# A change to a kernel

A Trainium2 kernel in raw Bass. Each change is traced through the code before it is run; then its result is given, and at the end why.

## The inputs

The reference program's inputs, by name, type and shape:

~~~text
dense_ctx: float32 [512, 16]
ids: int32 [512, 27]
tbl_0: float32 [1250, 128]
tbl_1: float32 [1000, 128]
tbl_2: float32 [12500, 128]
tbl_3: float32 [1250, 128]
tbl_4: float32 [125000, 128]
tbl_5: float32 [1000, 128]
tbl_6: float32 [12500, 128]
tbl_7: float32 [1000, 128]
tbl_8: float32 [1000, 128]
tbl_9: float32 [1250, 128]
tbl_10: float32 [1000, 128]
tbl_11: float32 [12500, 128]
tbl_12: float32 [12500, 128]
tbl_13: float32 [12500, 128]
tbl_14: float32 [12500, 128]
tbl_15: float32 [1250, 128]
tbl_16: float32 [1000, 128]
tbl_17: float32 [1000, 128]
tbl_18: float32 [1250, 128]
tbl_19: float32 [12500, 128]
tbl_20: float32 [12500, 128]
tbl_21: float32 [1250, 128]
tbl_22: float32 [1250, 128]
tbl_23: float32 [1250, 128]
tbl_24: float32 [1250, 128]
tbl_25: float32 [1000, 128]
tbl_26: float32 [1250, 128]
W_top1: float32 [367, 512]
b_top1: float32 [512]
W_top2: float32 [512, 256]
b_top2: float32 [256]
W_top3: float32 [256, 1]
~~~

## The kernel

This version passes the check below.

~~~python
from contextlib import ExitStack
import concourse.bass as bass
import concourse.mybir as mybir
import numpy as np
FP32 = mybir.dt.float32
FP32R = mybir.dt.float32r
INT32 = mybir.dt.int32
INT16 = mybir.dt.int16
ALU = mybir.AluOpType
ACT = mybir.ActivationFunctionType
P = 128
BATCH = 512
DIM = 128
ROWS = [1250, 1000, 12500, 1250, 125000, 1000, 12500, 1000, 1000, 1250, 1000, 12500, 12500, 12500,
        12500, 1250, 1000, 1000, 1250, 12500, 12500, 1250, 1250, 1250, 1250, 1000, 1250]
NF = len(ROWS)
DENSE = 16
H1, H2 = 512, 256
TILES = BATCH // P
NS = 10
SMALLEST = sorted(range(NF), key=lambda f: (ROWS[f], f))[:NS]
FULL = 4
SELECTED = SMALLEST[:2] + SMALLEST[8:] + SMALLEST[2:8]
LOOKED_UP = [f for f in range(NF) if f not in SELECTED]
SLOTS = LOOKED_UP + SELECTED
NL = len(LOOKED_UP)
CHUNKS = [-(-ROWS[f] // P) for f in SELECTED]
MAX_CHUNKS = max(CHUNKS)
SIZES = sorted(set(CHUNKS))
TABLE_SLOTS = NS - FULL
SLOT_CHUNKS = [max(CHUNKS[r::TABLE_SLOTS]) for r in range(TABLE_SLOTS)]
SLOT_AT = [sum(SLOT_CHUNKS[:r]) * DIM for r in range(TABLE_SLOTS + 1)]
PART = BATCH // 2
UNITS = [((k,), 0, BATCH) for k in range(FULL)]
UNITS += [((k, k + 1), h * PART, PART) for h in range(2) for k in range(FULL, NS, 2)]
NU = len(UNITS)
EARLY_UNITS = FULL + (NS - FULL) // 2
UNIT_PIECES = [[(k, c) for k in tables for c in range(0, CHUNKS[k], BATCH // count)]
               for tables, _, count in UNITS]
FIRST_PIECE = [sum(map(len, UNIT_PIECES[:u])) for u in range(NU + 1)]
ACT_PIECES = 2
DVE_PIECES = [FIRST_PIECE[u] + p for u in range(NU) for p in range(len(UNIT_PIECES[u]) - ACT_PIECES)]
DISTANCES = [sum(ACT_PIECES * BATCH // count for *_, count in UNITS[:u]) for u in range(NU + 1)]
FIRST_DVE = [FIRST_PIECE[u] - ACT_PIECES * u for u in range(NU + 1)]
FIRST_UNIT = [min(u for u in range(NU) if k in UNITS[u][0]) for k in range(NS)]
STEPS = [2] + [1] * (NS - 1)
STEPS_BY = [sum(STEPS[:k]) for k in range(NS + 1)]
PER_BANK = 4
NG = -(-NL // PER_BANK)
LOOKUP_GROUPS = [list(range(g * NL // NG, (g + 1) * NL // NG)) for g in range(NG)]
QUAD = 32
SIDE = P // QUAD
GROUPS = P // SIDE
HALF = GROUPS // 2
PARTS = 4
WIDTH = 4
def pack_plan():
    steps, pairs = [], []
    blocks = range(1, NF, WIDTH)
    for b0 in blocks:
        rows = min(WIDTH, NF - b0)
        steps.append(("rectangle", b0, rows, b0))
        pairs += [(a, b) for b in range(b0, b0 + rows) for a in range(b0)]
    for r in range(1, WIDTH):
        inner = [b0 for b0 in blocks if b0 + r < NF]
        steps.append(("triangles", r, len(inner), r))
        pairs += [(b0 + x, b0 + r) for b0 in inner for x in range(r)]
    return steps, pairs
def pair_view(square, kind, at, count, width):
    if kind == "rectangle":
        rows = square[:, at * QUAD:(at + count) * QUAD].rearrange("p (r x) -> p r x", x=QUAD)
        return rows[:, :, 0:width]
    diagonal = WIDTH * (QUAD + 1)
    first = (1 + at) * QUAD + 1
    rows = square[:, first:first + diagonal * count].rearrange("p (i y) -> p i y", y=diagonal)
    return rows[:, :, 0:width]
PACKING, PAIRS = pack_plan()
NPAIRS = NF * (NF - 1) // 2
FEATURES = NPAIRS + DENSE
K1 = -(-FEATURES // P)
K2, K3 = H1 // P, H2 // P
WRITTEN = [sum(count * width for *_, count, width in PACKING[:n]) for n in range(len(PACKING) + 1)]
PACKED_BY = [min(n for n, w in enumerate(WRITTEN) if w >= min((k + 1) * P, NPAIRS)) for k in range(K1)]
ROOM = WIDTH * (QUAD + 1) * -(-NF // WIDTH) + 2 * QUAD + 1
ONEHOT_RING = 8
ACT_RING = 2
RAW_RING = 4
ROWS_RING = 8
WARM_UP = 14
IDS_PIECES = [(0, 1), (1, 2), (2, FULL), (FULL, NS)]
IDS_PIECE = [n for n, (a, b) in enumerate(IDS_PIECES) for _ in range(a, b)]
UNIT_LOOKUPS = [1, 0, 1, 1, 1, 1, 2]
def feature_rows():
    at = []
    for a, b in PAIRS:
        i, j = sorted((SLOTS[a], SLOTS[b]))
        at.append(j * (j - 1) // 2 + i)
    return at + list(range(NPAIRS, FEATURES))
def schedule():
    lookups = [(t, g) for t in range(TILES) for g in range(NG)]
    order = []
    def transpose(n=1):
        for _ in range(n):
            order.append(("transpose", *lookups.pop(0)))
    def select(u, first=0, last=None):
        order.append(("select", u, first, len(UNIT_PIECES[u]) if last is None else last))
    def steps(t, *names):
        for name, *which in names:
            order.append((name, t, *which))
    def gram(t, *parts):
        order.extend(("gram", t, part) for part in parts)
    def split_for(u):
        order.extend(("split", k) for k in range(NS) if FIRST_UNIT[k] == u)
    def make(u):
        order.append(("make", u))
    make(0)
    split_for(0)
    split_for(1)
    make(1)
    split_for(2)
    for u in range(EARLY_UNITS):
        split_for(u + 3)
        select(u)
        if u + 2 <= EARLY_UNITS:
            make(u + 2)
        transpose(UNIT_LOOKUPS[u])
    a, b, c = range(EARLY_UNITS, NU)
    gram(0, 0)
    select(a, 0, 2)
    gram(0, 1)
    select(a, 2, 4)
    gram(0, 2)
    select(a, 4, 6)
    make(b)
    gram(0, 3)
    steps(0, ("pack",))
    select(a, 6)
    transpose()
    select(b)
    steps(0, ("features",))
    transpose(2)
    steps(0, ("layer1", 0), ("layer1", 1))
    gram(1, 0)
    steps(0, ("layer2", 0))
    gram(1, 1)
    steps(0, ("layer2", 1))
    transpose()
    gram(1, 2)
    steps(0, ("layer3",))
    make(c)
    gram(1, 3)
    steps(1, ("pack",))
    transpose()
    select(c)
    transpose(len(lookups) - NG)
    steps(1, ("features",))
    gram(2, 0)
    steps(1, ("layer1", 0))
    gram(2, 1)
    steps(1, ("layer1", 1))
    gram(2, 2)
    transpose()
    steps(1, ("layer2", 0))
    gram(2, 3)
    steps(2, ("pack",))
    steps(1, ("layer2", 1))
    transpose()
    steps(1, ("layer3",))
    transpose(len(lookups))
    gram(3, 0)
    steps(2, ("features",))
    gram(3, 1)
    steps(2, ("layer1", 0))
    gram(3, 2)
    steps(2, ("layer1", 1))
    gram(3, 3)
    steps(3, ("pack",))
    steps(2, ("layer2", 0), ("layer2", 1), ("layer3",))
    order.append(("warm", 4))
    steps(3, ("features",))
    order.append(("warm", 2))
    steps(3, ("layer1", 0), ("layer1", 1), ("layer2", 0), ("layer2", 1), ("layer3",))
    return order
SCHEDULE = schedule()
def tower(nc, dense, ids, ids_rows, tables, w1, b1, w2, b2, w3, out):
    with ExitStack() as ctx:
        def sb(name, shape, dt=FP32):
            return ctx.enter_context(nc.sbuf_tensor(name, shape, dt))
        def ps(name, shape):
            return ctx.enter_context(nc.psum_tensor(name, shape, FP32))
        def sem(name):
            return ctx.enter_context(nc.semaphore(name))
        ids_sb = sb("ids_sb", [P, TILES, NF], INT32)
        rows_sb = sb("rows_sb", [P, ROWS_RING, PER_BANK, DIM])
        embT = sb("embT", [P, TILES, P * NF + QUAD - NF])
        identity = sb("identity", [P, P])
        feats = sb("feats", [P, TILES, K1 * P])
        w3_sb = sb("w3_sb", [P, K3])
        b1_sb = sb("b1_sb", [P, K2])
        b2_sb = sb("b2_sb", [P, K3])
        ids_all = sb("ids_all", [P, NS, BATCH], INT16)
        raw = sb("raw", [P, RAW_RING, MAX_CHUNKS * DIM])
        hi = sb("hi", [P, SLOT_AT[-1]], FP32R)
        lo = sb("lo", [P, SLOT_AT[-1]], FP32R)
        onehot = sb("onehot", [P, ONEHOT_RING, BATCH], FP32R)
        onehot_act = sb("onehot_act", [P, ACT_RING, ACT_PIECES * BATCH], FP32R)
        number_i = sb("number_i", [P, len(SIZES), MAX_CHUNKS], INT32)
        number = sb("number", [P, len(SIZES), MAX_CHUNKS])
        minus = sb("minus", [P, len(SIZES), MAX_CHUNKS])
        w1_sb = sb("w1_sb", [P, K1, H1])
        w2_sb = sb("w2_sb", [P, K2, H2])
        sums = sb("sums", [P, NF, GROUPS])
        square = sb("square", [P, ROOM])
        featsT = sb("featsT", [P, K1 * P])
        h1T = sb("h1T", [P, K2 * P])
        h2T = sb("h2T", [P, K3 * P])
        y_sb = sb("y_sb", [1, BATCH])
        rowsT = ps("rowsT", [P, 2, BATCH])
        picked = ps("picked", [P, 2, BATCH])
        gram = ps("gram", [P, 2, BATCH])
        mlp = ps("mlp", [P, 2, BATCH])
        ids_in = sem("ids_in")
        gathered = [[sem(f"gathered_{t}_{g}") for g in range(NG)] for t in range(TILES)]
        table_in = [sem(f"table_in_{r}") for r in range(RAW_RING)]
        ids_all_in = [sem(f"ids_all_in_{n}") for n in range(len(IDS_PIECES))]
        small_in = sem("small_in")
        w1_in = sem("w1_in")
        w2_in = sem("w2_in")
        dense_in = sem("dense_in")
        out_done = sem("out_done")
        setup = sem("setup")
        number_done = sem("number_done")
        negated = sem("negated")
        pad_done = sem("pad_done")
        hi_done = sem("hi_done")
        lo_done = sem("lo_done")
        onehot_done = sem("onehot_done")
        distance_done = sem("distance_done")
        onehot_act_done = sem("onehot_act_done")
        piece_used = sem("piece_used")
        transposed = sem("transposed")
        lookups_read = sem("lookups_read")
        selected_read = sem("selected_read")
        gram_full = sem("gram_full")
        sums_act = sem("sums_act")
        sums_dve = sem("sums_dve")
        square_done = sem("square_done")
        packed = sem("packed")
        featsT_full = sem("featsT_full")
        featsT_done = sem("featsT_done")
        l1_full = sem("l1_full")
        h1_done = sem("h1_done")
        l2_full = sem("l2_full")
        h2_done = sem("h2_done")
        l3_full = sem("l3_full")
        y_done = sem("y_done")
        def samples(t):
            return embT[:, t, 0:P * NF].rearrange("p (s f) -> p s f", f=NF)
        def gram_entries(half):
            return gram[:, half, 0:NF * HALF].rearrange("p (j g) -> p j g", g=HALF)
        SETUP = len(SIZES) + 2
        def step_chunks(k, step):
            n = CHUNKS[k]
            return step * n // STEPS[k], (step + 1) * n // STEPS[k]
        def table_columns(k, first, last):
            at = SLOT_AT[k % TABLE_SLOTS]
            return slice(at + first * DIM, at + last * DIM)
        block = ctx.enter_context(nc.Block())
        @block.sync
        def _(sp):
            def load_ids(n):
                first, last = IDS_PIECES[n]
                sp.dma_start(ids_all[:, first:last, :],
                             ids_rows[first:last, :].unsqueeze(0).broadcast_to([P, last - first, BATCH])
                             ).then_inc(ids_all_in[n], 16)
            def load_table(k):
                n = CHUNKS[k]
                if k >= 2:
                    sp.wait_ge(table_in[(k - 2) % RAW_RING], 16 * ((k - 2) // RAW_RING + 1))
                if k >= RAW_RING:
                    sp.wait_ge(lo_done, STEPS_BY[k - RAW_RING + 1])
                sp.dma_start(raw[:, k % RAW_RING, 0:n * DIM],
                             tables[SELECTED[k]].rearrange("(p c) d -> p (c d)", c=n)
                             ).then_inc(table_in[k % RAW_RING], 16)
            sp.dma_start(ids_sb[:, :, :], ids).then_inc(ids_in, 16)
            load_ids(0)
            sp.wait_ge(ids_in, 16)
            load_table(0)
            load_table(1)
            load_ids(1)
            load_table(2)
            load_ids(2)
            load_table(3)
            load_table(4)
            load_ids(3)
            for k in range(5, NS):
                load_table(k)
            for dst, src in ((w3_sb, w3), (b1_sb, b1), (b2_sb, b2)):
                sp.dma_start(dst[:, :], src).then_inc(small_in, 16)
            sp.dma_start(feats[:, :, NPAIRS:FEATURES], dense.rearrange("(t p) e -> p t e", p=P)).then_inc(dense_in, 16)
            sp.dma_start(w1_sb[:, :, :], w1.rearrange("(k p) n -> p k n", p=P)).then_inc(w1_in, 16)
            sp.dma_start(w2_sb[:, :, :], w2.rearrange("(k p) n -> p k n", p=P)).then_inc(w2_in, 16)
            sp.wait_ge(y_done, TILES)
            sp.dma_start(out.rearrange("n o -> o n"), y_sb[:, :]).then_inc(out_done, 16)
            sp.wait_ge(out_done, 16)
        @block.gpsimd
        def _(pool):
            for n, chunks in enumerate(SIZES):
                pool.iota(number_i[:, n, 0:chunks], pattern=[[1, chunks]], base=0,
                          channel_multiplier=chunks).then_inc(setup, 1)
            pool.memset(identity[:, :], 0.0).then_inc(setup, 1)
            pool.wait_ge(setup, len(SIZES) + 1)
            pool.affine_select(out=identity[:, :], in_=identity[:, :], compare_op=ALU.not_equal, fill=1.0,
                               base=0, pattern=[[-1, P]], channel_multiplier=1).then_inc(setup, 1)
            pool.wait_ge(ids_in, 16)
            for t in range(TILES):
                for g, group in enumerate(LOOKUP_GROUPS):
                    n = t * NG + g
                    if n >= ROWS_RING:
                        pool.wait_ge(transposed, n - ROWS_RING + 1)
                    for x, slot in enumerate(group):
                        f = LOOKED_UP[slot]
                        pool.indirect_dma_start(
                            rows_sb[:, n % ROWS_RING, x, :], None, tables[f],
                            bass.IndirectOffsetOnAxis(ap=ids_sb[:, t, f:f + 1], axis=0),
                        ).then_inc(gathered[t][g], 16)
        @block.scalar
        def _(act):
            def split_hi(k):
                act.wait_ge(table_in[k % RAW_RING], 16 * (k // RAW_RING + 1))
                if k >= TABLE_SLOTS:
                    act.wait_ge(piece_used, FIRST_PIECE[FIRST_UNIT[k - TABLE_SLOTS] + 1])
                for step in range(STEPS[k]):
                    first, last = step_chunks(k, step)
                    act.activation(hi[:, table_columns(k, first, last)],
                                   raw[:, k % RAW_RING, first * DIM:last * DIM], ACT.Copy).then_inc(hi_done, 1)
            def read_selected(u):
                tables, first, count = UNITS[u]
                act.wait_ge(piece_used, FIRST_PIECE[u + 1])
                n = len(tables)
                slot = NL + tables[0]
                t0, t1 = first // P, (first + count) // P
                filled = embT[:, t0:t1, 0:P * NF].rearrange("p t (s f) -> p t s f", f=NF)
                if n == 1:
                    act.activation(filled[:, :, :, slot], picked[:, u % 2, :].rearrange("p (t s) -> p t s", s=P),
                                   ACT.Copy).then_inc(selected_read, 1)
                else:
                    act.activation(filled[:, :, :, slot:slot + n],
                                   picked[:, u % 2, :].rearrange("p (k t s) -> p t s k", k=n, s=P),
                                   ACT.Copy).then_inc(selected_read, 1)
            def read_lookups(t, g):
                group = LOOKUP_GROUPS[g]
                act.wait_ge(transposed, t * NG + g + 1)
                act.activation(samples(t)[:, :, group[0]:group[-1] + 1],
                               rowsT[:, (t * NG + g) % 2, 0:len(group) * P].rearrange("p (f s) -> p s f", s=P),
                               ACT.Copy).then_inc(lookups_read, 1)
            def onehots_act(u):
                tables, first, count = UNITS[u]
                r = u % ACT_RING
                act.wait_ge(ids_all_in[IDS_PIECE[tables[-1]]], 16)
                if u >= ACT_RING:
                    act.wait_ge(piece_used, FIRST_PIECE[u - ACT_RING + 1])
                for p in range(ACT_PIECES):
                    k, c = UNIT_PIECES[u][p - ACT_PIECES]
                    size = SIZES.index(CHUNKS[k])
                    for x in range(BATCH // count):
                        column = p * BATCH + x * count
                        act.activation(onehot_act[:, r, column:column + count],
                                       ids_all[:, k, first:first + count], ACT.Abs,
                                       bias=minus[:, size, c + x:c + x + 1]).then_inc(distance_done, 1)
                act.wait_ge(distance_done, DISTANCES[u + 1])
                act.activation(onehot_act[:, r, :], onehot_act[:, r, :], ACT.Relu,
                               bias=1.0, scale=-1.0).then_inc(onehot_act_done, 1)
            act.wait_ge(number_done, len(SIZES))
            for n, chunks in enumerate(SIZES):
                act.activation(minus[:, n, 0:chunks], number[:, n, 0:chunks], ACT.Copy,
                               scale=-1.0).then_inc(negated, 1)
            act.wait_ge(negated, len(SIZES))
            for step in SCHEDULE:
                if step[0] == "split":
                    split_hi(step[1])
                elif step[0] == "make":
                    onehots_act(step[1])
                elif step[0] == "select":
                    _, u, first, last = step
                    if last == len(UNIT_PIECES[u]):
                        read_selected(u)
                elif step[0] == "transpose":
                    read_lookups(step[1], step[2])
                elif step[0] == "gram":
                    _, t, part = step
                    if part == 1:
                        act.wait_ge(gram_full, 2 * t + 1)
                        if t:
                            act.wait_ge(square_done, t)
                        act.activation(sums[:, :, 0:HALF], gram_entries(0), ACT.Copy).then_inc(sums_act, 1)
                elif step[0] == "features":
                    t = step[1]
                    act.wait_ge(featsT_full, t + 1)
                    if t:
                        act.wait_ge(l1_full, 2 * t)
                    act.activation(featsT[:, :], mlp[:, 0, 0:K1 * P], ACT.Copy).then_inc(featsT_done, 1)
                elif step[0] == "layer1":
                    _, t, half = step
                    if t == 0 and half == 0:
                        act.wait_ge(small_in, 16 * 3)
                    if t and half == 0:
                        act.wait_ge(l2_full, K3 * t)
                    act.wait_ge(l1_full, 2 * t + half + 1)
                    for m in range(2 * half, 2 * half + 2):
                        act.activation(h1T[:, m * P:(m + 1) * P], mlp[:, half, (m % 2) * P:(m % 2 + 1) * P],
                                       ACT.Relu, bias=b1_sb[:, m:m + 1]).then_inc(h1_done, 1)
                elif step[0] == "layer2":
                    _, t, m = step
                    if t and m == 0:
                        act.wait_ge(l3_full, t)
                    act.wait_ge(l2_full, K3 * t + m + 1)
                    act.activation(h2T[:, m * P:(m + 1) * P], mlp[:, m, 0:P], ACT.Relu,
                                   bias=b2_sb[:, m:m + 1]).then_inc(h2_done, 1)
        @block.vector
        def _(dve):
            def split_lo(k):
                for step in range(STEPS[k]):
                    first, last = step_chunks(k, step)
                    dve.wait_ge(hi_done, STEPS_BY[k] + step + 1)
                    dve.tensor_tensor(lo[:, table_columns(k, first, last)],
                                      raw[:, k % RAW_RING, first * DIM:last * DIM],
                                      hi[:, table_columns(k, first, last)], ALU.subtract).then_inc(lo_done, 1)
            def onehots(u):
                tables, first, count = UNITS[u]
                dve.wait_ge(ids_all_in[IDS_PIECE[tables[-1]]], 16)
                for p in range(0, len(UNIT_PIECES[u]) - ACT_PIECES, 2):
                    k, c = UNIT_PIECES[u][p]
                    size = SIZES.index(CHUNKS[k])
                    n = FIRST_DVE[u] + p
                    x = 2 * BATCH // count
                    if n >= ONEHOT_RING:
                        dve.wait_ge(piece_used, DVE_PIECES[n + 1 - ONEHOT_RING] + 1)
                    r = n % ONEHOT_RING
                    columns = onehot[:, r:r + 2, :].rearrange("p r (x s) -> p (r x) s", s=count)
                    for y in range(x):
                        made = dve.tensor_scalar(columns[:, y, :], ids_all[:, k, first:first + count],
                                                 number[:, size, c + y:c + y + 1], None, ALU.is_equal)
                    made.then_inc(onehot_done, 2)
            dve.wait_ge(setup, len(SIZES))
            for n, chunks in enumerate(SIZES):
                dve.tensor_copy(number[:, n, 0:chunks], number_i[:, n, 0:chunks]).then_inc(number_done, 1)
            dve.memset(embT[:, :, P * NF:], 0.0).then_inc(pad_done, 1)
            dve.memset(feats[:, :, FEATURES:K1 * P], 0.0).then_inc(pad_done, 1)
            dve.wait_ge(number_done, len(SIZES))
            for step in SCHEDULE:
                if step[0] == "make":
                    onehots(step[1])
                elif step[0] == "split":
                    split_lo(step[1])
                elif step[0] == "gram":
                    _, t, part = step
                    if part == PARTS - 1:
                        dve.wait_ge(gram_full, 2 * t + 2)
                        if t:
                            dve.wait_ge(square_done, t)
                        dve.tensor_copy(sums[:, :, HALF:GROUPS], gram_entries(1)).then_inc(sums_dve, 1)
                elif step[0] == "pack":
                    t = step[1]
                    dve.wait_ge(sums_act, t + 1)
                    dve.wait_ge(sums_dve, t + 1)
                    if t:
                        dve.wait_ge(packed, len(PACKING) * t)
                    dve.transpose(square[:, 0:NF * QUAD], sums[:, :, :].rearrange("p j g -> p (j g)")
                                  ).then_inc(square_done, 1)
                    dve.wait_ge(square_done, t + 1)
                    for at, packing in zip(WRITTEN, PACKING):
                        count, width = packing[2:]
                        dst = feats[:, t, at:at + count * width].rearrange("p (r x) -> p r x", x=width)
                        dve.tensor_copy(dst, pair_view(square, *packing)).then_inc(packed, 1)
                elif step[0] == "layer3":
                    t = step[1]
                    dve.wait_ge(l3_full, t + 1)
                    dve.tensor_copy(y_sb[:, t * P:(t + 1) * P], mlp[0:1, 0, 0:P]).then_inc(y_done, 1)
        @block.tensor
        def _(pe):
            pe.wait_ge(setup, SETUP)
            for _ in range(WARM_UP):
                pe.matmul(rowsT[:, 1, 0:P], identity[:, :], identity[:, :], start=True, stop=True)
            for step in SCHEDULE:
                if step[0] == "select":
                    _, u, first, last = step
                    tables, _, count = UNITS[u]
                    if u >= 2 and first == 0:
                        pe.wait_ge(selected_read, u - 1)
                    for p in range(first, last):
                        k, c0 = UNIT_PIECES[u][p]
                        made_by_dve = len(UNIT_PIECES[u]) - ACT_PIECES
                        if p < made_by_dve:
                            n = FIRST_DVE[u] + p
                            pe.wait_ge(onehot_done, n + 1)
                            ones = onehot[:, n % ONEHOT_RING, :]
                        else:
                            pe.wait_ge(onehot_act_done, u + 1)
                            column = (p - made_by_dve) * BATCH
                            ones = onehot_act[:, u % ACT_RING, column:column + BATCH]
                        at = tables.index(k) * count
                        for x in range(BATCH // count):
                            c = c0 + x
                            step_of = c * STEPS[k] // CHUNKS[k]
                            new = u == FIRST_UNIT[k] and c == step_chunks(k, step_of)[0]
                            if new:
                                pe.wait_ge(hi_done, STEPS_BY[k] + step_of + 1)
                            pe.matmul(picked[:, u % 2, at:at + count], hi[:, table_columns(k, c, c + 1)],
                                      ones[:, x * count:(x + 1) * count], start=(c == 0), stop=False)
                            if new:
                                pe.wait_ge(lo_done, STEPS_BY[k] + step_of + 1)
                            final = pe.matmul(picked[:, u % 2, at:at + count], lo[:, table_columns(k, c, c + 1)],
                                              ones[:, x * count:(x + 1) * count],
                                              start=False, stop=(c == CHUNKS[k] - 1))
                        final.then_inc(piece_used, 1)
                elif step[0] == "transpose":
                    _, t, g = step
                    n = t * NG + g
                    pe.wait_ge(gathered[t][g], 16 * len(LOOKUP_GROUPS[g]))
                    if n >= 2:
                        pe.wait_ge(lookups_read, n - 1)
                    for x in range(len(LOOKUP_GROUPS[g])):
                        last = pe.transpose(rowsT[:, n % 2, x * P:(x + 1) * P],
                                            rows_sb[:, n % ROWS_RING, x, :], identity[:, :])
                    last.then_inc(transposed, 1)
                elif step[0] == "gram":
                    _, t, part = step
                    half, first = part // 2, part % 2 * HALF // 2
                    if part == 0:
                        if t == 0:
                            pe.wait_ge(pad_done, 2)
                        pe.wait_ge(selected_read, EARLY_UNITS if t < 2 else NU)
                        pe.wait_ge(lookups_read, NG * (t + 1))
                    if t and first == 0:
                        pe.wait_ge(sums_act if half == 0 else sums_dve, t)
                    for g in range(first, first + HALF // 2):
                        for q in range(SIDE):
                            at = (q * QUAD + half * HALF + g) * NF
                            last = pe.matmul(gram_entries(half)[q * QUAD:(q + 1) * QUAD, :, g],
                                             embT[:, t, at:at + QUAD], embT[:, t, at:at + NF],
                                             start=True, stop=True)
                    if first:
                        last.then_inc(gram_full, 1)
                elif step[0] == "warm":
                    pe.wait_ge(lookups_read, NG * TILES)
                    for _ in range(step[1]):
                        pe.matmul(rowsT[:, 0, 0:P], identity[:, :], identity[:, :], start=True, stop=True)
                elif step[0] == "features":
                    t = step[1]
                    if t == 0:
                        pe.wait_ge(dense_in, 16)
                    if t:
                        pe.wait_ge(y_done, t)
                    for k in range(K1):
                        pe.wait_ge(packed, len(PACKING) * t + PACKED_BY[k])
                        last = pe.transpose(mlp[:, 0, k * P:(k + 1) * P],
                                            feats[:, t, k * P:(k + 1) * P], identity[:, :])
                    last.then_inc(featsT_full, 1)
                elif step[0] == "layer1":
                    _, t, half = step
                    if t == 0 and half == 0:
                        pe.wait_ge(w1_in, 16)
                    pe.wait_ge(featsT_done, t + 1)
                    for m in range(2 * half, 2 * half + 2):
                        for k in range(K1):
                            last = pe.matmul(mlp[:, half, (m % 2) * P:(m % 2 + 1) * P], w1_sb[:, k, m * P:(m + 1) * P],
                                             featsT[:, k * P:(k + 1) * P], start=(k == 0), stop=(k == K1 - 1))
                    last.then_inc(l1_full, 1)
                elif step[0] == "layer2":
                    _, t, m = step
                    if t == 0 and m == 0:
                        pe.wait_ge(w2_in, 16)
                    for k in range(K2):
                        pe.wait_ge(h1_done, K2 * t + (K2 if m else max(k + 1, 2)))
                        last = pe.matmul(mlp[:, m, 0:P], w2_sb[:, k, m * P:(m + 1) * P],
                                         h1T[:, k * P:(k + 1) * P], start=(k == 0), stop=(k == K2 - 1))
                    last.then_inc(l2_full, 1)
                elif step[0] == "layer3":
                    t = step[1]
                    if t == 0:
                        pe.wait_ge(small_in, 16 * 3)
                    for k in range(K3):
                        pe.wait_ge(h2_done, K3 * t + k + 1)
                        last = pe.matmul(mlp[0:1, 0, 0:P], w3_sb[:, k:k + 1], h2T[:, k * P:(k + 1) * P],
                                         start=(k == 0), stop=(k == K3 - 1))
                    last.then_inc(l3_full, 1)
def kernel(**inputs):
    import concourse.bacc as bacc
    from concourse.bass_utils import run_bass_kernel_spmd
    def columns(v):
        return np.ascontiguousarray(np.asarray(v).reshape(-1, P).T)
    def table(f):
        rows = np.asarray(inputs[f"tbl_{f}"])
        if f not in SELECTED:
            return np.ascontiguousarray(rows)
        padded = np.zeros((CHUNKS[SELECTED.index(f)] * P, DIM), rows.dtype)
        padded[:ROWS[f]] = rows
        return padded
    w1 = np.asarray(inputs["W_top1"])
    w1_rows = np.zeros((K1 * P, H1), w1.dtype)
    w1_rows[:FEATURES] = w1[feature_rows()]
    ids = np.ascontiguousarray(inputs["ids"])
    arrays = {
        "in_dense": np.ascontiguousarray(inputs["dense_ctx"]),
        "in_ids": np.ascontiguousarray(ids.reshape(TILES, P, NF).transpose(1, 0, 2)),
        "in_ids_rows": np.ascontiguousarray(ids.T[SELECTED]).view(np.int16).reshape(NS, BATCH, 2)[:, :, 0].copy(),
        **{f"in_tbl_{f}": table(f) for f in range(NF)},
        "in_w1": w1_rows,
        "in_b1": columns(inputs["b_top1"]),
        "in_w2": np.ascontiguousarray(inputs["W_top2"]),
        "in_b2": columns(inputs["b_top2"]),
        "in_w3": columns(inputs["W_top3"]),
    }
    nc = bacc.Bacc("TRN2", target_bir_lowering=False, num_devices=1)
    dram = {name: nc.dram_tensor(name, a.shape, mybir.dt.from_np(a.dtype), kind="ExternalInput").ap()
            for name, a in arrays.items()}
    y = nc.dram_tensor("out_y", (BATCH, 1), FP32, kind="ExternalOutput").ap()
    tower(nc, dram["in_dense"], dram["in_ids"], dram["in_ids_rows"], [dram[f"in_tbl_{f}"] for f in range(NF)],
          dram["in_w1"], dram["in_b1"], dram["in_w2"], dram["in_b2"], dram["in_w3"], y)
    return run_bass_kernel_spmd(nc, [arrays], core_ids=[0]).results[0]["out_y"]
~~~

## The check

Each version is built for the chip and then run in the instruction-level simulator with its race detector on. The run must end, and the outputs must be finite and agree with the reference within bounds. A version can fail by a data race, a semaphore race, a deadlock, NaN or inf, wrong values, a read of memory that it has not written, or a refusal by the build. The simulator fills memory that was never written with NaN and refuses most reads of bytes that still belong to an earlier tile.

## Change 1, to the kernel above

~~~diff
--- before.py
+++ after.py
@@ -53,6 +53,10 @@
 GROUPS = P // SIDE
 HALF = GROUPS // 2
 PARTS = 4
+LAST = TILES - 1
+MIXED = NL // SIDE * SIDE
+RUN = QUAD // PARTS
+assert NL - MIXED <= PER_BANK and MIXED // SIDE == PER_BANK and NG == PARTS + 1
 WIDTH = 4
 def pack_plan():
     steps, pairs = [], []
@@ -90,6 +94,10 @@
 IDS_PIECES = [(0, 1), (1, 2), (2, FULL), (FULL, NS)]
 IDS_PIECE = [n for n, (a, b) in enumerate(IDS_PIECES) for _ in range(a, b)]
 UNIT_LOOKUPS = [1, 0, 1, 1, 1, 1, 2]
+def lookups_of(t, g):
+    if t < LAST:
+        return LOOKUP_GROUPS[g]
+    return list(range(MIXED, NL)) if g == 0 else [(g - 1, x) for x in range(MIXED // SIDE)]
 def feature_rows():
     at = []
     for a, b in PAIRS:
@@ -166,23 +174,26 @@
     steps(1, ("layer2", 1))
     transpose()
     steps(1, ("layer3",))
-    transpose(len(lookups))
     gram(3, 0)
+    transpose()
     steps(2, ("features",))
     gram(3, 1)
     steps(2, ("layer1", 0))
+    transpose()
+    steps(2, ("layer1", 1))
     gram(3, 2)
-    steps(2, ("layer1", 1))
+    transpose()
+    steps(2, ("layer2", 0))
     gram(3, 3)
     steps(3, ("pack",))
-    steps(2, ("layer2", 0), ("layer2", 1), ("layer3",))
+    steps(2, ("layer2", 1), ("layer3",))
     order.append(("warm", 4))
     steps(3, ("features",))
     order.append(("warm", 2))
     steps(3, ("layer1", 0), ("layer1", 1), ("layer2", 0), ("layer2", 1), ("layer3",))
     return order
 SCHEDULE = schedule()
-def tower(nc, dense, ids, ids_rows, tables, w1, b1, w2, b2, w3, out):
+def tower(nc, dense, ids, ids_rows, ids_mixed, first_rows, tables, mixed_tables, w1, b1, w2, b2, w3, out):
     with ExitStack() as ctx:
         def sb(name, shape, dt=FP32):
             return ctx.enter_context(nc.sbuf_tensor(name, shape, dt))
@@ -191,6 +202,7 @@
         def sem(name):
             return ctx.enter_context(nc.semaphore(name))
         ids_sb = sb("ids_sb", [P, TILES, NF], INT32)
+        mixed_sb = sb("mixed_sb", [P, 3, PARTS * MIXED // SIDE], INT32)
         rows_sb = sb("rows_sb", [P, ROWS_RING, PER_BANK, DIM])
         embT = sb("embT", [P, TILES, P * NF + QUAD - NF])
         identity = sb("identity", [P, P])
@@ -230,6 +242,8 @@
         out_done = sem("out_done")
         setup = sem("setup")
         number_done = sem("number_done")
+        mixed_in = sem("mixed_in")
+        mixed_done = sem("mixed_done")
         negated = sem("negated")
         pad_done = sem("pad_done")
         hi_done = sem("hi_done")
@@ -256,8 +270,13 @@
         y_done = sem("y_done")
         def samples(t):
             return embT[:, t, 0:P * NF].rearrange("p (s f) -> p s f", f=NF)
+        def part_samples(i):
+            return embT[:, LAST, 0:P * NF].rearrange("p (q i k f) -> p f q i k", i=PARTS, k=RUN, f=NF
+                                                     )[:, 0:MIXED, :, i, :]
         def gram_entries(half):
             return gram[:, half, 0:NF * HALF].rearrange("p (j g) -> p j g", g=HALF)
+        def features_bank(t):
+            return picked[:, t % 2, 0:K1 * P] if t >= 2 else mlp[:, 0, 0:K1 * P]
         SETUP = len(SIZES) + 2
         def step_chunks(k, step):
             n = CHUNKS[k]
@@ -293,6 +312,8 @@
             load_table(3)
             load_table(4)
             load_ids(3)
+            sp.dma_start(mixed_sb[:, 0, :], ids_mixed).then_inc(mixed_in, 16)
+            sp.dma_start(mixed_sb[:, 1, :], first_rows).then_inc(mixed_in, 16)
             for k in range(5, NS):
                 load_table(k)
             for dst, src in ((w3_sb, w3), (b1_sb, b1), (b2_sb, b2)):
@@ -314,15 +335,24 @@
                                base=0, pattern=[[-1, P]], channel_multiplier=1).then_inc(setup, 1)
             pool.wait_ge(ids_in, 16)
             for t in range(TILES):
-                for g, group in enumerate(LOOKUP_GROUPS):
+                for g in range(NG):
                     n = t * NG + g
                     if n >= ROWS_RING:
                         pool.wait_ge(transposed, n - ROWS_RING + 1)
-                    for x, slot in enumerate(group):
-                        f = LOOKED_UP[slot]
+                    if t == LAST and g == 1:
+                        pool.wait_ge(mixed_done, 1)
+                    for x, which in enumerate(lookups_of(t, g)):
+                        if t == LAST and g:
+                            table = mixed_tables
+                            at = which[0] * (MIXED // SIDE) + which[1]
+                            rows = mixed_sb[:, 2, at:at + 1]
+                        else:
+                            f = LOOKED_UP[which]
+                            table = tables[f]
+                            rows = ids_sb[:, t, f:f + 1]
                         pool.indirect_dma_start(
-                            rows_sb[:, n % ROWS_RING, x, :], None, tables[f],
-                            bass.IndirectOffsetOnAxis(ap=ids_sb[:, t, f:f + 1], axis=0),
+                            rows_sb[:, n % ROWS_RING, x, :], None, table,
+                            bass.IndirectOffsetOnAxis(ap=rows, axis=0),
                         ).then_inc(gathered[t][g], 16)
         @block.scalar
         def _(act):
@@ -349,11 +379,16 @@
                                    picked[:, u % 2, :].rearrange("p (k t s) -> p t s k", k=n, s=P),
                                    ACT.Copy).then_inc(selected_read, 1)
             def read_lookups(t, g):
-                group = LOOKUP_GROUPS[g]
+                group = lookups_of(t, g)
+                arrived = rowsT[:, (t * NG + g) % 2, 0:len(group) * P]
                 act.wait_ge(transposed, t * NG + g + 1)
-                act.activation(samples(t)[:, :, group[0]:group[-1] + 1],
-                               rowsT[:, (t * NG + g) % 2, 0:len(group) * P].rearrange("p (f s) -> p s f", s=P),
-                               ACT.Copy).then_inc(lookups_read, 1)
+                if t == LAST and g:
+                    act.activation(part_samples(g - 1), arrived.rearrange("p (f q k) -> p f q k", q=SIDE, k=RUN),
+                                   ACT.Copy).then_inc(lookups_read, 1)
+                else:
+                    act.activation(samples(t)[:, :, group[0]:group[-1] + 1],
+                                   arrived.rearrange("p (f s) -> p s f", s=P),
+                                   ACT.Copy).then_inc(lookups_read, 1)
             def onehots_act(u):
                 tables, first, count = UNITS[u]
                 r = u % ACT_RING
@@ -399,7 +434,7 @@
                     act.wait_ge(featsT_full, t + 1)
                     if t:
                         act.wait_ge(l1_full, 2 * t)
-                    act.activation(featsT[:, :], mlp[:, 0, 0:K1 * P], ACT.Copy).then_inc(featsT_done, 1)
+                    act.activation(featsT[:, :], features_bank(t), ACT.Copy).then_inc(featsT_done, 1)
                 elif step[0] == "layer1":
                     _, t, half = step
                     if t == 0 and half == 0:
@@ -423,9 +458,11 @@
                 for step in range(STEPS[k]):
                     first, last = step_chunks(k, step)
                     dve.wait_ge(hi_done, STEPS_BY[k] + step + 1)
-                    dve.tensor_tensor(lo[:, table_columns(k, first, last)],
-                                      raw[:, k % RAW_RING, first * DIM:last * DIM],
-                                      hi[:, table_columns(k, first, last)], ALU.subtract).then_inc(lo_done, 1)
+                    for c in range(first, last, 2):
+                        left = dve.tensor_tensor(lo[:, table_columns(k, c, c + 2)],
+                                                 raw[:, k % RAW_RING, c * DIM:(c + 2) * DIM],
+                                                 hi[:, table_columns(k, c, c + 2)], ALU.subtract)
+                    left.then_inc(lo_done, 1)
             def onehots(u):
                 tables, first, count = UNITS[u]
                 dve.wait_ge(ids_all_in[IDS_PIECE[tables[-1]]], 16)
@@ -462,6 +499,10 @@
                         dve.tensor_copy(sums[:, :, HALF:GROUPS], gram_entries(1)).then_inc(sums_dve, 1)
                 elif step[0] == "pack":
                     t = step[1]
+                    if t == 0:
+                        dve.wait_ge(mixed_in, 32)
+                        dve.tensor_tensor(mixed_sb[:, 2, :], mixed_sb[:, 0, :], mixed_sb[:, 1, :], ALU.add
+                                          ).then_inc(mixed_done, 1)
                     dve.wait_ge(sums_act, t + 1)
                     dve.wait_ge(sums_dve, t + 1)
                     if t:
@@ -517,10 +558,10 @@
                 elif step[0] == "transpose":
                     _, t, g = step
                     n = t * NG + g
-                    pe.wait_ge(gathered[t][g], 16 * len(LOOKUP_GROUPS[g]))
+                    pe.wait_ge(gathered[t][g], 16 * len(lookups_of(t, g)))
                     if n >= 2:
                         pe.wait_ge(lookups_read, n - 1)
-                    for x in range(len(LOOKUP_GROUPS[g])):
+                    for x in range(len(lookups_of(t, g))):
                         last = pe.transpose(rowsT[:, n % 2, x * P:(x + 1) * P],
                                             rows_sb[:, n % ROWS_RING, x, :], identity[:, :])
                     last.then_inc(transposed, 1)
@@ -531,7 +572,10 @@
                         if t == 0:
                             pe.wait_ge(pad_done, 2)
                         pe.wait_ge(selected_read, EARLY_UNITS if t < 2 else NU)
-                        pe.wait_ge(lookups_read, NG * (t + 1))
+                        if t < LAST:
+                            pe.wait_ge(lookups_read, NG * (t + 1))
+                    if t == LAST:
+                        pe.wait_ge(lookups_read, NG * LAST + 2 + part)
                     if t and first == 0:
                         pe.wait_ge(sums_act if half == 0 else sums_dve, t)
                     for g in range(first, first + HALF // 2):
@@ -550,11 +594,11 @@
                     t = step[1]
                     if t == 0:
                         pe.wait_ge(dense_in, 16)
-                    if t:
+                    if t == 1:
                         pe.wait_ge(y_done, t)
                     for k in range(K1):
                         pe.wait_ge(packed, len(PACKING) * t + PACKED_BY[k])
-                        last = pe.transpose(mlp[:, 0, k * P:(k + 1) * P],
+                        last = pe.transpose(features_bank(t)[:, k * P:(k + 1) * P],
                                             feats[:, t, k * P:(k + 1) * P], identity[:, :])
                     last.then_inc(featsT_full, 1)
                 elif step[0] == "layer1":
@@ -562,6 +606,8 @@
                     if t == 0 and half == 0:
                         pe.wait_ge(w1_in, 16)
                     pe.wait_ge(featsT_done, t + 1)
+                    if t >= 2 and half == 0:
+                        pe.wait_ge(y_done, t)
                     for m in range(2 * half, 2 * half + 2):
                         for k in range(K1):
                             last = pe.matmul(mlp[:, half, (m % 2) * P:(m % 2 + 1) * P], w1_sb[:, k, m * P:(m + 1) * P],
@@ -612,10 +658,19 @@
         "in_b2": columns(inputs["b_top2"]),
         "in_w3": columns(inputs["W_top3"]),
     }
+    by_part = ids[LAST * P:, LOOKED_UP[:MIXED]].reshape(SIDE, PARTS, RUN, MIXED // SIDE, SIDE)
+    firsts = np.cumsum([0] + [ROWS[f] for f in LOOKED_UP[:MIXED - 1]]).reshape(MIXED // SIDE, SIDE).T
+    arrays |= {
+        "in_ids_mixed": np.ascontiguousarray(by_part.transpose(4, 0, 2, 1, 3)).reshape(P, -1),
+        "in_first_rows": np.ascontiguousarray(np.broadcast_to(
+            firsts[:, None, None, :], (SIDE, QUAD, PARTS, MIXED // SIDE))).reshape(P, -1).astype(ids.dtype),
+        "in_mixed_tables": np.concatenate([np.asarray(inputs[f"tbl_{f}"]) for f in LOOKED_UP[:MIXED]]),
+    }
     nc = bacc.Bacc("TRN2", target_bir_lowering=False, num_devices=1)
     dram = {name: nc.dram_tensor(name, a.shape, mybir.dt.from_np(a.dtype), kind="ExternalInput").ap()
             for name, a in arrays.items()}
     y = nc.dram_tensor("out_y", (BATCH, 1), FP32, kind="ExternalOutput").ap()
-    tower(nc, dram["in_dense"], dram["in_ids"], dram["in_ids_rows"], [dram[f"in_tbl_{f}"] for f in range(NF)],
+    tower(nc, dram["in_dense"], dram["in_ids"], dram["in_ids_rows"], dram["in_ids_mixed"],
+          dram["in_first_rows"], [dram[f"in_tbl_{f}"] for f in range(NF)], dram["in_mixed_tables"],
           dram["in_w1"], dram["in_b1"], dram["in_w2"], dram["in_b2"], dram["in_w3"], y)
     return run_bass_kernel_spmd(nc, [arrays], core_ids=[0]).results[0]["out_y"]
~~~

### Trace

1. Hunks in order.
- Constants `LAST`=3, `MIXED`, `RUN` and an assert.
- `lookups_of`: regroups tile 3's lookups.
- `schedule`: tile 3's last three transposes now sit between `gram(3, …)` parts; layer steps move.
- `mixed_sb` [128,3,16] INT32; semaphores `mixed_in`, `mixed_done`.
- `part_samples` view of `embT`; `features_bank` puts features of t=2,3 in `picked`.
- SP: two loads into `mixed_sb`.
- Pool: gathers from `mixed_tables`.
- ACT: `read_lookups` with a new destination; `features` copy source.
- DVE: `split_lo` in pairs of chunks; int32 add at pack 0.
- PE: transpose counts, gram waits, feature waits and bank, `layer1` wait.
- Host: `in_ids_mixed`, `in_first_rows`, `in_mixed_tables`.

2. Constants. NF=27, NS=10, so NL=17 and NG=5. SIDE=4 gives MIXED=16, MIXED//SIDE=4, RUN=8. The assert needs 1<=4, 4==4 and 5==5, and holds. Group 0 of tile 3 is slot 16; groups 1 to 4 are `(g-1, x)` for x in 0..3.

3. Does the host layout match the gather? `by_part` has axes (q, i, k, x, s), with sample = 32q+8i+k and slot = 4x+s. `transpose(4, 0, 2, 1, 3)` gives partition 32s+8q+k and column 4i+x. Pool uses `at = which[0] * 4 + which[1]` = 4i+x. `firsts` becomes (s, x) holding the cumulative start of slot 4x+s, in the concatenation's order. They agree. The sums are a few hundred thousand at most, below 2^24, the limit the Trainium skill's VectorE page gives for exact integers through its fp32 path.

4. Does the evacuation match? The transpose puts piece x at columns 128x+32s+8q+k. Splitting as `(f q k)` gives f=4x+s, the slot. `part_samples(i)` addresses ((4q+i)*8+k)*27+f for f in 0..15: [P,16,4,8], the same shape as the source. Indices are right.

5. Are the mixed ids ordered? Two DMAs each add 16 to `mixed_in`; DVE waits for 32, the full total, then adds and increments `mixed_done`; Pool waits for 1 before g=1 of tile 3. SP issues the loads before `load_table(5)`, and nothing before them depends on pack 0. Closed by `dve.wait_ge(mixed_in, 32)` and `pool.wait_ge(mixed_done, 1)`.

6. Schedule count. Early units make 7 transposes, then 8, then 10, 11, 12; `transpose(len(lookups) - NG)` pops 8-5=3 to reach 15; two single ones reach 17. The next three follow gram(3,0), gram(3,1) and gram(3,2), totalling 20. PE waits for 15+2+part: 17, 18, 19, 20. Each is reachable: ACT evacuates the 17th before any gram(3) step, and the 18th right after gram(3,0), where part 0 makes ACT do nothing. No cycle appears there. The Pool ring wait for n=16 is `transposed`>=9, reached long before.

7. Features bank. K1=3, 384 columns, fits one 512-column bank. t=2 uses `picked` bank 0, t=3 bank 1. Could an ACT read of selected data still be running? gram(2,0) waits `selected_read`>=NU=10 on PE earlier. The `mlp` bank 0 overwrite then happens at `layer1` of t>=2, and `pe.wait_ge(y_done, t)` covers the previous tile's y read. DVE reaches layer3(1) after pack 2, without needing layer1(2), so no deadlock.

8. `split_lo`. Chunk ranges are (0,4), (4,8), (0,8) and (0,10), all even, so steps of 2 never overrun. The increment rides the final subtraction; VectorE's queue is strict FIFO and every subtraction reads data already covered by `hi_done`. No new reader of an intermediate result precedes that increment.

9. Gram reads, tile 3. Part 0 has half=0, first=0, g=0..7, samples 32q+0..7, exactly those of i=0. But the stationary operand is `embT[:, t, at:at + QUAD]`: 32 columns, while a sample has 27. Question: who wrote the other five columns? For g=7, q=0, at=7*27=189, so the operand is columns 189..220. Sample 7 ends at 215; columns 216..220 are sample 8, slots 0..4. Sample 8 belongs to i=1.

10. Which writes cover sample 8, slots 0..4, in tile 3? Slots 17..26 come from `read_selected`, slot 16 from group 0. Slots 0..15 come only from `part_samples(1)`, that is `read_lookups(3, 2)`, the 18th evacuation. It waits `transposed`>=18, which PE raises in the transpose after gram(3,0). So it certainly comes later. The only memset is `embT[:, :, P * NF:]`, columns 3456 on. Those five columns are unwritten when gram(3,0) reads them, on every schedule. The previous version waited for all 20 evacuations first.

11. Is it also a race? PE matmuls complete in program order by the Trainium skill's TensorE page, so the later transpose's increment orders the read before ACT's write. No race; just an unwritten read. The same happens at q=1..3, and in part 1 (sample 15 reads 16) and part 2 (sample 23 reads 24). Part 3's overrun reaches sample 32(q+1), written by part 0, or the memset pad.

12. Does it reach the output? Columns 27..31 of the stationary operand feed output partitions 27..31 of the quadrant. NaN lands in `gram`, is copied to `sums`, and the 32x32 transpose puts it in `square` at offsets 27..31 of each 32. `pair_view` reads offsets below 27, so y itself would stay finite. The fault is nevertheless a matmul reading memory that has not been written, which the check names as a failure, with NaN in PSUM and in `sums` following from it.

13. Weighing. Layout, semaphores, banks and ordering close. The unwritten five columns at gram(3,0) are met on every schedule. The forecast is a failure for reading never-written memory; the nearest alternative label is NaN on the way, and a pass remains possible only if reads into unused rows are tolerated.

Verdict before the run: it reads memory that it has not written, or goes out of bounds (chance of passing: 13 in 100).

### Result

The version read memory that it had not written, or went out of bounds.

~~~text
RuntimeError: Attempt to read data for sbuf tensor embT (id: 9) accessed memory that's partially uninitialized
~~~

## Trying a fix

Steps 9 and 10 found it: `embT` in the message is the stationary operand of `gram(3, 0)`, whose columns 216 to 220 nobody has written. Steps 11's repeats are the same slip. The five-column overruns need a defined value, ordered before ACT's evacuations.

~~~diff
--- before.py
+++ after.py
@@ -412,4 +412,5 @@
                                scale=-1.0).then_inc(negated, 1)
             act.wait_ge(negated, len(SIZES))
+            act.wait_ge(pad_done, 3)
             for step in SCHEDULE:
                 if step[0] == "split":
@@ -484,4 +485,6 @@
                 dve.tensor_copy(number[:, n, 0:chunks], number_i[:, n, 0:chunks]).then_inc(number_done, 1)
             dve.memset(embT[:, :, P * NF:], 0.0).then_inc(pad_done, 1)
+            run_starts = embT[:, LAST, 0:P * NF].rearrange("p (m r f) -> p m r f", r=RUN, f=NF)
+            dve.memset(run_starts[:, :, 0, 0:QUAD - NF], 0.0).then_inc(pad_done, 1)
             dve.memset(feats[:, :, FEATURES:K1 * P], 0.0).then_inc(pad_done, 1)
             dve.wait_ge(number_done, len(SIZES))
@@ -571,5 +574,5 @@
                     if part == 0:
                         if t == 0:
-                            pe.wait_ge(pad_done, 2)
+                            pe.wait_ge(pad_done, 3)
                         pe.wait_ge(selected_read, EARLY_UNITS if t < 2 else NU)
                         if t < LAST:
~~~

The new memset zeroes slots 0 to 4 of every eighth sample of tile 3, which covers each part's overrun. ACT and PE both wait for all three `pad_done` increments, so real rows overwrite the zeros in order. DVE reaches its memsets without waiting for ACT, so no cycle arises. The overrun feeds only rows that `pair_view` skips. What remains is a fault that the early stop hid in the mixed gather or the moved banks. Chance of passing: 86 in 100.

The patched version passed the check.

The run confirms that zeros at the run starts satisfy the check; the patched version was not run on a chip. The patch cures the fault for the check: the overrun now reads defined bytes, ordered before ACT's writes, and the loosened gram waits stay. ACT waits for three memsets before its first split, which is earlier than needed: a wait before tile 3's part evacuations would do. The same memset mends parts 1 and 2.

## Why change 1 failed

The deciding rule, no read of unwritten memory, is the checker's, by the message. Before the change, `pe.wait_ge(lookups_read, NG * (t + 1))` held tile 3's first gram part until the whole tile was filled, so the overrun always met written samples or the zeroed pad behind the last sample. By the code, the stray columns reach only gram rows that `pair_view` never takes, so a chip's output would likely be unharmed; not run.

On a chip. Only the checker objects to this; by the code and the pages no harm to the result on a chip follows (not run).

The trace in hindsight. The forecast was right. Steps 9 and 10 decided it and hold: the operand is wider than a sample, and one later evacuation is the sole writer of the extra columns. The result settles step 13's doubt whether a read that feeds only unused rows is tolerated: it is refused. Step 12's NaN in `gram` and `sums` was not seen, since the run stopped at the read of `embT`. The patched version passed, so the check met no second fault behind this one.

To carry over. When a wait on a whole tile is loosened to waits on its parts, compare the full width of each matmul operand, padding columns included, with what has been filled by then.
